# A change to a kernel

A Trainium2 kernel in raw Bass. Each change is traced through the code before it is run; then its result is given, and at the end why.

## The inputs

From the reference program:

~~~python
kernel_name = 'mk_seq_postln_d1_jaxref_r8_70a0e4'
~~~

The reference program's inputs, by name, type and shape:

~~~text
L0_attn_states: float32 [8, 256, 128]
L0_attn_Wq: float32 [128, 1024]
L0_attn_bq: float32 [1024]
L0_attn_Wk: float32 [128, 1024]
L0_attn_bk: float32 [1024]
L0_attn_Wv: float32 [128, 1024]
L0_attn_bv: float32 [1024]
L0_attn_Wo: float32 [1024, 128]
L0_attn_bo: float32 [128]
L0_ffn_centroids: float32 [8, 128]
L0_ffn_ln_g: float32 [8, 128]
L0_ffn_ln_b: float32 [8, 128]
L0_ffn_w1: float32 [8, 512, 128]
L0_ffn_b1: float32 [8, 512]
L0_ffn_w2: float32 [8, 128, 512]
L0_ffn_b2: float32 [8, 128]
~~~

## The kernel

This version passes the check below. Parts that the changes do not touch are left out, as marked.

~~~python
import math
from contextlib import ExitStack
import concourse.bass as bass
from concourse import mybir
from concourse.alu_op_type import AluOpType as ALU
ACT = mybir.ActivationFunctionType
AX = mybir.AxisListType
F32 = mybir.dt.float32
F32R = mybir.dt.float32r
BF16 = mybir.dt.bfloat16
F16 = mybir.dt.float16
I32 = mybir.dt.int32
U32 = mybir.dt.uint32
P = 128
EPS = 1e-5
BLOCK_TILES = 4
BLOCK = BLOCK_TILES * P
# ... lines 18 to 24 left out
def value_units(k):
    if k < 0:
        return (0, 1)
    if k < 5:
        return ((2, 3), (4,), (5,), (6,), (7, 8))[k]
    return (k + 4,)
def bank_plan(groups):
    last = groups // 8 - 1
    plan = [("q", 0), ("k", 0)] + [("v", m) for m in value_units(-1)]
    for k in range(groups):
# ... lines 35 to 38 left out
        plan += [("v", m) for m in value_units(k) if m < groups]
# ... lines 40 to 51 left out
WORK_BANKS = 2
# ... lines 53 to 55 left out
def attention_moe(nc, x, Wq, bq, Wk, bk, Wv, bv, Wo, bo, cen, ln_g, ln_b, w1, b1, w2, b2, out):
    B, S, D = x.shape
    HD = Wq.shape[1]
# ... lines 59 to 61 left out
    C = HD // P
    BLOCKS = N // BLOCK
# ... lines 64 to 66 left out
    WBC = F + FK + 2
    SLOTS = E * N + PAD_TILES * P
    assert (S, D, DH * 2, C, BLOCK) == (2 * P, P, P, 8, 2 * S)
    slots = nc.dram_tensor("slots", [SLOTS, ROW], F32, kind="Internal").ap()
    x_rows = x.rearrange("b s d -> (b s) d")
    out_rows = out.rearrange("b s d -> (b s) d")
    with ExitStack() as ctx:
        def sb(name, shape, dt=F32):
            return ctx.enter_context(nc.sbuf_tensor(name, shape, dt))
        def sem(name):
            return ctx.enter_context(nc.semaphore(name))
        ps_scores = ctx.enter_context(nc.psum_tensor("ps_scores", [P, 3, 512], F32))
        ps_ctx = ctx.enter_context(nc.psum_tensor("ps_ctx", [P, 2, 512], F32))
        ps_work = ctx.enter_context(nc.psum_tensor("ps_work", [P, WORK_BANKS, 512], F32))
        ps_proj = ctx.enter_context(nc.psum_tensor("ps_proj", [P, 512], F32))
        EX = BLOCK_TILES * DV
        beside = ps_ctx[:, :, EX:EX + P]
        beside_aff = ps_ctx[:, 0, EX + P:EX + P + BLOCK_TILES * E]
        beside_rank = ps_ctx[:, 1, EX + P:EX + P + BLOCK_TILES * E]
        ps_down = [ps_scores[:, 2, 0:D], ps_proj[:, 0:D]]
# ... lines 87 to 93 stand in the diff
        upto = sb("upto", [P, E, E])
        tile_ids = sb("tile_ids", [P, TILES])
# ... lines 96 to 102 stand in the diff
        xT_lo = sb("xT_lo", [P, 2, BLOCK], F32R)
        w_hi = [sb(f"w_hi{n}", [P, HD], F32R) for n in range(4)]
        w_lo = [sb(f"w_lo{n}", [P, HD], F32R) for n in range(4)]
        w2T = sb("w2T", [P, E * F])
        qT, kT, v32 = (w2T[:, n * 2 * BLOCK:(n + 1) * 2 * BLOCK].rearrange("p (a c) -> p a c", a=2) for n in range(3))
        v_hi = sb("v_hi", [P, BLOCK_TILES, 2 * C, DV], F16)
        v_lo = sb("v_lo", [P, BLOCK_TILES, 2 * C, DH], F16)
        p_hi = sb("p_hi", [P, 2, 3 * BLOCK], F16)
        p_lo = sb("p_lo", [P, 2, 3 * BLOCK], F16)
        log_factor = sb("log_factor", [P, 1])
        probs = sb("probs", [P, 2, 3 * BLOCK])
        rden = sb("rden", [P, 2, BLOCK_TILES, 1])
        ctxn = sb("ctxn", [P, 2, BLOCK_TILES, 2, DH])
# ... lines 116 to 122 stand in the diff
        squares = sb("squares", [P, 2, BLOCK_TILES, 1])
        roots = sb("roots", [P, 2, BLOCK_TILES, 1])
        rvar = sb("rvar", [P, BLOCK_TILES, 1])
        inner = sb("inner", [P, BLOCK_TILES, 1])
        minus_half = sb("minus_half", [P, 2, BLOCK_TILES, 1])
        ones32 = sb("ones32", [P, P])
        gate = sb("gate", [P, BLOCK_TILES, 1])
        both = sb("both", [P, BLOCK_TILES, 1])
        pay = sb("pay", [P, BLOCK_TILES, ROW])
        pay_last = sb("pay_last", [P, BLOCK_TILES, ROW])
        yT = sb("yT", [P, 2, BLOCK])
        cenT = sb("cenT", [P, E])
        aff = sb("aff", [P, BLOCK_TILES, E])
        top = sb("top", [P, BLOCK_TILES, 1])
        best = sb("best", [P, BLOCK_TILES, E])
        best_id = sb("best_id", [P, BLOCK_TILES, E])
        first = sb("first", [P, BLOCK_TILES, 1])
        exp_neg = sb("exp_neg", [P, BLOCK_TILES, 1])
        exp_one = sb("exp_one", [P, BLOCK_TILES, 1])
        chosen = sb("chosen", [P, BLOCK_TILES, E], BF16)
# ... lines 143 to 152 left out
        stage = wb[:, 0:4 * HD]
# ... lines 154 to 170 left out
            return free[side][:, at:taken[side]].rearrange("p (a d) -> p a d", a=parts)
        wst = over_weights(0, RING, WBC)
        xx = over_weights(0, RING, D)
        fin = over_weights(0, RING, D)
        xg = over_weights(1, LOADS, ROW)
        hin = over_weights(1, 2, P)
        hT = over_weights(1, 2, FK * P)
        fy = over_weights(1, 2, D)
        fz = over_weights(1, 2, D)
        sd3 = sb("sd3", [P, 2, 1])
        st3 = sb("st3", [P, 2, 6])
        mv3 = sb("mv3", [P, 2, 2])
        rs3 = sb("rs3", [P, 2, 1])
        eps = sb("eps", [P, 1])
        consts_ready = sem("consts_ready")
        memset_done = sem("memset_done")
        ident_ready = sem("ident_ready")
        w_hi_ready = [[sem(f"w_hi_ready{n}_{h}") for h in range(2)] for n in range(3)]
        wout_hi_ready = sem("wout_hi_ready")
        x_loaded = [sem(f"x_loaded{n}") for n in range(2)]
# ... lines 191 to 198 stand in the diff
        first_x_turned = sem("first_x_turned")
        small_ready = sem("small_ready")
        slots_filled = sem("slots_filled")
# ... lines 202 to 208 stand in the diff
        work_filled = [sem(f"work_filled{b}") for b in range(WORK_BANKS)]
        work_drained = [sem(f"work_drained{b}") for b in range(WORK_BANKS)]
        scores_ready = sem("scores_ready")
        head_scored = sem("head_scored")
        exp_done = sem("exp_done")
        probs_masked = sem("probs_masked")
# ... lines 215 to 220 stand in the diff
        xT_split = sem("xT_split")
        yT_ready = sem("yT_ready")
        xsum_ready = sem("xsum_ready")
        aff_taken = sem("aff_taken")
        pay_ready = sem("pay_ready")
        cT_hi_ready = sem("cT_hi_ready")
        proj_filled = sem("proj_filled")
        proj_drained = sem("proj_drained")
        var_ready = sem("var_ready")
        rstd_ready = sem("rstd_ready")
        mvout_ready = sem("mvout_ready")
        sdout_ready = sem("sdout_ready")
        top_ready = sem("top_ready")
        expneg_ready = sem("expneg_ready")
        chosen_ready = sem("chosen_ready")
        seen_ready = sem("seen_ready")
        slot_ready = sem("slot_ready")
        scatter_begun = sem("scatter_begun")
        scattered = sem("scattered")
        turned = sem("turned")
# ... lines 241 to 256 left out
        GROUPS = 8 * BLOCKS
        plan = bank_plan(GROUPS)
        slots_of = slot_plan(BLOCKS)
        slots_before = [sum(len(v) for at, v in slots_of.items() if at < k) for k in range(GROUPS + 1)]
        place_in_plan = {what: at for at, what in enumerate(plan)}
        def work(kind, n):
            at = place_in_plan[(kind, n)]
            return at % WORK_BANKS, at // WORK_BANKS + 1
        def wait(eng, s, value):
            if value > 0:
                eng.wait_ge(s, value)
        def table_row(n, engine, most, tiles=TILES):
            _, values = nc.values_load_multi_w_load_instructions(
                table[0:1, n, 0:tiles], engines=(engine,), min_val=0, max_val=most,
                skip_runtime_bounds_check_because="the table's values are clamped to the experts' and slots' ranges")
            return values
        BQ, BK, BO, B1, LG, LB, CEN = 0, C, 2 * C, 2 * C + 1, 2 * C + 1 + E * FK, 2 * C + 1 + E * FK + E, 2 * C + 1 + E * FK + 2 * E
        SMALL = CEN + E
        N_SMALL = 5
        HALF = HD // 2
        block = ctx.enter_context(nc.Block())
        @block.sync
        def _(sp):
            x_tiles = x_rows.rearrange("(t p) d -> p t d", p=P)
            sp.dma_start(x_all[:, 0:BLOCK_TILES, :], x_tiles[:, 0:BLOCK_TILES, :]).then_inc(x_loaded[0], 16)
            for h in range(2):
                if h == 1:
                    sp.wait_ge(memset_done, 1)
                    for row, n, src in ((BO, 1, bo.rearrange("(c p) -> c p", p=P)), (B1, E * FK, b1.rearrange("e (k p) -> (e k) p", p=P)),
                                        (LG, E, ln_g), (LB, E, ln_b), (CEN, E, cen)):
                        sp.dma_start(small_rows[row:row + n, :], src).then_inc(small_loaded, 16)
# ... lines 288 to 295 stand in the diff
            sp.wait_ge(exp_done, 2)
            sp.dma_start(w1n[:].rearrange("p (e k) d -> p e k d", e=E),
                         w1.rearrange("e (k p) d -> p e k d", p=P)).then_inc(wffn_loaded, 16)
            sp.dma_start(w2n[:], w2.rearrange("e d f -> d e f")).then_inc(wffn_loaded, 16)
            sp.dma_start(b2_all[:].rearrange("p e d -> p (e d)"),
                         b2.rearrange("e d -> (e d)").partition_broadcast(P)).then_inc(wffn_loaded, 16)
            sp.wait_ge(consts_ready, 1)
            tiles = SLOTS // P
            per = tiles // 4
            view = slots.rearrange("(n p) c -> p n c", p=P)
            for n in range(4):
                sp.dma_start(view[:, n * per:(n + 1) * per, :],
                             fill[:].unsqueeze(1).broadcast_to([P, per, ROW])).then_inc(slots_filled, 16)
            sp.wait_ge(table_ready, 1)
            experts = table_row(0, mybir.EngineType.SP, E - 1)
            def load_weights(j):
                if j >= RING:
                    sp.wait_ge(hT_ready, FK * (j - RING + 1))
                sp.dma_start(wst[:, j % RING, :], wb[:, bass.ds(experts[j] * WBC, WBC)]).then_inc(wst_loaded[j % RING], 16)
            def load_rows(j):
                if j >= LOADS:
                    sp.wait_ge(stored[j % LOADS], 16 * (j // LOADS))
                sp.dma_start(xg[:, j % LOADS, :], slots[bass.ds(rows[j], P), :]).then_inc(slots_loaded[j % LOADS], 16)
            sp.wait_ge(turn_drained, 2 * E)
            load_weights(0)
            load_weights(1)
            rows = table_row(1, mybir.EngineType.SP, SLOTS - P)
            sp.wait_ge(scattered, 16 * BLOCKS * BLOCK_TILES)
            for j in range(2, TILES):
                load_weights(j)
                if j + 2 < TILES:
                    load_rows(j + 2)
        @block.gpsimd
        def _(pool):
            count = [0]
            def link(ins):
                count[0] += 1
                ins.then_inc(pool_step, 1)
                pool.wait_ge(pool_step, count[0])
            pool.memset(small_rows[:], 0.0).then_inc(memset_done, 1)
# ... lines 336 to 342 stand in the diff
            link(pool.memset(ones[:], 1.0))
            link(pool.affine_select(out=before[:], in_=ones[:], compare_op=ALU.is_gt, fill=0.0, base=0,
                                    pattern=[[1, P]], channel_multiplier=-1))
            pool.iota(region[:], pattern=[[N, E]], base=0, channel_multiplier=0, allow_small_or_imprecise_dtypes=True)
            pool.iota(ids_below[:], pattern=[[1, E]], base=-E, channel_multiplier=0, allow_small_or_imprecise_dtypes=True)
            pool.iota(thresholds[:], pattern=[[P, 16]], base=0, channel_multiplier=0, allow_small_or_imprecise_dtypes=True)
            pool.iota(tile_ids[:], pattern=[[1, TILES]], base=0, channel_multiplier=0, allow_small_or_imprecise_dtypes=True)
            pool.iota(token_f[:], pattern=[[P, BLOCK_TILES]], base=0, channel_multiplier=1, allow_small_or_imprecise_dtypes=True)
            link(pool.memset(upto[:], 1.0))
            link(pool.affine_select(out=upto[:], in_=upto[:], compare_op=ALU.is_ge, fill=0.0, base=0,
                                    pattern=[[1, E], [-1, E]], channel_multiplier=0))
            link(pool.memset(v_hi[:, :, :, DH:DV], VALUE_FACTOR))
            link(pool.memset(log_factor[:], math.log(PROB_FACTOR)))
            link(pool.memset(pay[:], 0.0))
            link(pool.memset(pay_last[:], 0.0))
# ... lines 358 to 364 stand in the diff
                    pool.wait_ge(exp_done, 2 * g + part + 1)
                    v = probs[:, par, start:end].rearrange("p (n q) -> p n q", q=step)[:, :, 0:P]
                    pool.affine_select(out=v, in_=v, compare_op=ALU.is_ge, fill=0.0, base=0,
                                       pattern=[[0, 4], [1, P]], channel_multiplier=-1).then_inc(probs_masked, 1)
            def root(b):
                pool.wait_ge(var_ready, b + 1)
                pool.tensor_tensor(roots[:], squares[:], minus_half[:], ALU.pow).then_inc(rstd_ready, 1)
            def sum_xT(b):
                wait(pool, aff_taken, b - 1)
                pool.wait_ge(xT_split, 2 * (b + 1))
                pool.tensor_tensor(yT[:, b % 2, :], xT_hi[:, b % 2, :].bitcast(F32), xT_lo[:, b % 2, :].bitcast(F32),
                                   ALU.add).then_inc(xsum_ready, 1)
            def add_attn(b):
                pool.wait_ge(xsum_ready, b + 1)
                pool.wait_ge(proj_drained, b + 1)
                pool.tensor_tensor(yT[:, b % 2, :], yT[:, b % 2, :], aT[:], ALU.add).then_inc(yT_ready, 1)
            def scatter(b, t):
                if b == 0 and t == 0:
                    pool.wait_ge(slots_filled, 64)
                pool.wait_ge(slot_ready, b + 1)
# ... lines 385 to 388 left out
            for k in range(GROUPS):
# ... lines 390 to 399 left out
            for t in range(BLOCK_TILES):
                scatter(BLOCKS - 2, t)
            root(BLOCKS - 1)
            for t in range(BLOCK_TILES):
                scatter(BLOCKS - 1, t)
                if t == 2:
                    pool.nop().then_inc(scatter_begun, 1)
            for j in range(TILES):
                pool.wait_ge(fin_ready, j + 1)
                pool.indirect_dma_start(out_rows, bass.IndirectOffsetOnAxis(
                    ap=xg.bitcast(U32)[:, j % LOADS, TOKEN:TOKEN + 1], axis=0), fin[:, j % RING, :], None,
                    bounds_check=N - 1, oob_is_err=False).then_inc(stored[j % LOADS], 16)
            for q in range(LOADS):
                pool.wait_ge(stored[q], 16 * len(range(q, TILES, LOADS)))
        @block.scalar
        def _(act):
            def tanh_qk(g):
                for kind, dst, base in (("q", qT, BQ), ("k", kT, BK)):
                    b, n = work(kind, g)
                    act.wait_ge(work_filled[b], n)
                    act.activation(dst[:, g % 2, :], ps_work[:, b, :], ACT.Tanh,
# ... lines 421 to 429 stand in the diff
                for cols in (slice(0, 2 * BLOCK), slice(2 * BLOCK, 3 * BLOCK)):
                    act.activation(probs[:, g % 2, cols], ps[:, cols], ACT.Exp, scale=DH ** -0.5,
                                   bias=log_factor[:]).then_inc(exp_done, 1)
            def high_probs(g):
                for part, cols in enumerate((slice(0, 2 * BLOCK), slice(2 * BLOCK, 3 * BLOCK))):
                    act.wait_ge(probs_masked, 2 * g + part + 1)
                    act.copy(p_hi[:, g % 2, cols], probs[:, g % 2, cols]).then_inc(p_hi_ready, 1)
            def high_ctx(g):
                b, n = work("ctxT", g)
                act.wait_ge(work_filled[b], n)
                act.copy(cT_hi[:, g % 2, :], ps_work[:, b, :]).then_inc(cT_hi_ready, 1)
            def tanh_out(b):
                act.wait_ge(proj_filled, b + 1)
                act.activation(aT[:], ps_proj[:], ACT.Tanh, bias=small[:, BO:BO + 1]).then_inc(proj_drained, 1)
            def exp_gate(blk):
                act.wait_ge(top_ready, blk + 1)
                act.activation(exp_neg[:], gate[:], ACT.Exp, scale=-1.0).then_inc(expneg_ready, 1)
            def high_weights(n, h):
                at = n * HD + h * HALF
                act.wait_ge(wqkv_loaded[n][h], 16)
                act.copy(w_hi[n][:, h * HALF:(h + 1) * HALF], stage[:, at:at + HALF]).then_inc(w_hi_ready[n][h], 1)
# ... lines 451 to 462 left out
            act.wait_ge(consts_ready, 2)
            for m in value_units(-1):
# ... lines 465 to 469 left out
            for k in range(GROUPS):
# ... lines 471 to 474 left out
                if k + 1 < GROUPS:
                    tanh_qk(k + 1)
                if k == GROUPS - 1:
# ... lines 478 to 480 left out
                if k < GROUPS - 1:
# ... lines 482 to 484 left out
                for m in value_units(k):
                    if m < GROUPS:
                        tanh_v(m)
                if k == 0:
                    act.wait_ge(wout_loaded, 16)
                    act.copy(w_hi[3][:], stage[:, 3 * HD:4 * HD]).then_inc(wout_hi_ready, 1)
            high_ctx(GROUPS - 2)
# ... lines 492 to 498 left out
            high_ctx(GROUPS - 1)
# ... lines 500 to 520 left out
                        xg[:, j % LOADS, BACK:BACK + 1]).then_inc(twice_ready, 1)
            def deviation(j):
                act.wait_ge(mvout_ready, j + 1)
                act.activation(sd3[:, j % 2, :], mv3[:, j % 2, 1:2], ACT.Sqrt, bias=eps[:]).then_inc(sdout_ready, 1)
            for j in range(TILES + 3):
                if j < TILES:
                    relu(j)
                    twice(j)
                if 2 <= j < TILES + 2:
                    deviation(j - 2)
        @block.vector
        def _(dve):
            links = [0]
            def link(ins):
                links[0] += 1
                ins.then_inc(dve_step, 1)
                dve.wait_ge(dve_step, links[0])
            def low_weights(n, h):
                at = n * HD + h * HALF
                dve.wait_ge(w_hi_ready[n][h], 1)
# ... lines 541 to 551 stand in the diff
            def split_first_xT():
                dve.wait_ge(first_x_turned, 1)
                split_xT(0, ps_proj[:], slice(0, BLOCK)).then_inc(xT_split, 2)
            def split_xT_beside(blk, h):
                src = beside
                wait(dve, xsum_ready, blk - 1)
                hi, lo = (w[:, blk % 2, h * 2 * P:(h + 1) * 2 * P].rearrange("p (a c) -> p a c", a=2)
                          for w in (xT_hi, xT_lo))
                link(dve.tensor_copy(hi, src))
                dve.tensor_tensor(lo, src, hi, ALU.subtract).then_inc(beside_drained, 1)
                dve.sem_inc(xT_split, 1)
            def normalise(g):
                dve.wait_ge(ctx_ready, g + 1)
                c = ps_ctx[:, :, 0:BLOCK_TILES * DV].rearrange("p h (t e) -> p h t e", e=DV)
                link(dve.reciprocal(rden[:], c[:, :, :, DH:DV]))
                dve.tensor_tensor(ctxn[:, g % 2].rearrange("p t h d -> p h t d"), c[:, :, :, 0:DH],
                                  rden[:].broadcast_to([P, 2, BLOCK_TILES, DH]), ALU.mult).then_inc(ctx_normed, 1)
            def low_probs(g, part):
                cols = (slice(0, 2 * BLOCK), slice(2 * BLOCK, 3 * BLOCK))[part]
                dve.wait_ge(p_hi_ready, 2 * g + part + 1)
# ... lines 572 to 580 stand in the diff
                                         op0=ALU.mult, op1=ALU.subtract).then_inc(v_split, 1)
            def low_ctx(g):
                b, n = work("ctxT", g)
                dve.wait_ge(cT_hi_ready, g + 1)
                dve.tensor_tensor(cT_lo[:, g % 2, :], ps_work[:, b, :], cT_hi[:, g % 2, :],
                                  ALU.subtract).then_inc(work_drained[b], 1)
            def stats_of(tiles):
                for t in tiles:
                    last = dve.bn_stats(stats[:, t, :], y[:, t, :])
                return last
            def moments():
                for t in range(BLOCK_TILES):
                    last = dve.bn_aggr(mv[:, t, :], stats[:, t, :])
                link(last)
                var = mv[:, :, 1:2]
                link(dve.tensor_scalar(squares[:, 0], var, EPS, None, ALU.add))
                dve.reciprocal(rvar[:], squares[:, 0])
                link(dve.scalar_tensor_tensor(out=inner[:], in0=squares[:, 0], scalar=EPS, in1=var, op0=ALU.mult,
                                              op1=ALU.add))
                dve.tensor_tensor(squares[:, 1], inner[:], rvar[:], ALU.mult).then_inc(var_ready, 1)
            def residual_beside(blk, h):
                at = blk * BLOCK_TILES + 2 * h
                link(dve.tensor_tensor(y[:, 2 * h:2 * h + 2, :], beside, x_all[:, at:at + 2, :], ALU.add))
                dve.sem_inc(beside_drained, 1)
# ... lines 605 to 607 left out
            def last_residual():
                blk = BLOCKS - 1
                b, n = work("attn", blk)
                dve.wait_ge(work_filled[b], n)
                dve.tensor_tensor(y[:].rearrange("p t d -> p (t d)"), ps_work[:, b, :],
                                  x_all[:, blk * BLOCK_TILES:(blk + 1) * BLOCK_TILES, :].rearrange("p t d -> p (t d)"),
                                  ALU.add).then_inc(work_drained[b], 1)
                dve.wait_ge(work_drained[b], n)
            def layer_norm_1(blk):
                dve.wait_ge(rstd_ready, blk + 1)
                wait(dve, scattered, 16 * BLOCK_TILES * blk)
# ... lines 619 to 621 left out
            def normed_rows(tiles, rows=pay):
                for t in tiles:
                    last = dve.tensor_scalar(rows[:, t, 0:D], y[:, t, :], mv[:, t, 0:1], both[:, t, :],
                                             ALU.subtract, ALU.mult)
# ... lines 626 to 629 left out
            def centre_centroids():
                dve.scalar_tensor_tensor(out=cenT[:], in0=beside_aff[:, 0:E], scalar=-1.0 / D, in1=cenT[:],
                                         op0=ALU.mult, op1=ALU.add).then_inc(beside_drained, 1)
            def take_aff_beside(blk):
                link(dve.tensor_copy(aff[:], beside_aff.rearrange("p (t e) -> p t e", e=E)))
                dve.sem_inc(beside_drained, 1)
                dve.sem_inc(aff_taken, 1)
# ... lines 637 to 646 left out
            def last_choice():
                b, n = work("aff", BLOCKS - 1)
                dve.wait_ge(work_filled[b], n)
                src = ps_work[:, b, 0:BLOCK_TILES * E].rearrange("p (t e) -> p t e", e=E)
                link(dve.tensor_reduce(top[:], src, AX.X, ALU.max))
                link(dve.tensor_tensor(best[:], src, top[:].broadcast_to([P, BLOCK_TILES, E]), ALU.is_ge))
                dve.sem_inc(work_drained[b], 1)
# ... lines 654 to 657 left out
            def add_region(src):
                link(dve.tensor_tensor(slot8[:], src.rearrange("p (t e) -> p t e", e=E),
                                       region[:].unsqueeze(1).broadcast_to([P, BLOCK_TILES, E]), ALU.add))
            def take_ranks_beside(blk):
                add_region(beside_rank)
                dve.sem_inc(beside_drained, 1)
            def take_ranks(blk):
                b, n = work("rank", blk)
                dve.wait_ge(work_filled[b], n)
                add_region(ps_work[:, b, 0:BLOCK_TILES * E])
                dve.sem_inc(work_drained[b], 1)
            def place(blk):
                dve.wait_ge(expneg_ready, blk + 1)
                link(dve.tensor_scalar(exp_one[:], exp_neg[:], 1.0, None, ALU.add))
                dve.reciprocal(pay[:, :, ALPHA:ALPHA + 1], exp_one[:])
                dve.tensor_copy(pay[:].bitcast(I32)[:, :, TOKEN:TOKEN + 1], token_f[:]).then_inc(pay_ready, 1)
                dve.tensor_scalar(token_f[:], token_f[:], float(BLOCK), None, ALU.add)
            def place_slots(blk):
                link(dve.tensor_tensor(slot8c[:], slot8[:], chosen[:], ALU.mult))
                link(dve.tensor_reduce(slot_f[:], slot8c[:], AX.X, ALU.add))
                dve.tensor_copy(slot_i[:, blk % 2, :].unsqueeze(2), slot_f[:]).then_inc(slot_ready, 1)
                if blk < BLOCKS - 1:
                    link(dve.tensor_reduce(block_sum[:], chosen[:].rearrange("p t e -> p e t"), AX.X, ALU.add))
                    dve.tensor_tensor(seen[:].unsqueeze(2), seen[:].unsqueeze(2), block_sum[:], ALU.add).then_inc(seen_ready, 1)
# ... lines 682 to 696 stand in the diff
            dve.memset(seen[:], 0.0).then_inc(seen_ready, 1)
            def drain_beside(k):
                for kind, b, h in slots_of.get(k, ()):
                    if kind == "xT":
                        split_xT_beside(b, h)
                    elif kind == "attn":
                        residual_beside(b, h)
                    elif kind == "csum":
                        centre_centroids()
                    elif kind == "aff":
                        take_aff_beside(b)
                    else:
                        take_ranks_beside(b)
            dve.wait_ge(x_loaded[1], 16)
            for k in range(GROUPS):
                i, s = k % 8, k // 8
                if k >= 1:
                    normalise(k - 1)
# ... lines 715 to 727 stand in the diff
                if s >= 1 and i == 4:
                    layer_norm_1(s - 1)
                if s >= 1 and i == 5:
                    choose(s - 1)
                    scale_gate(s - 1)
                if 1 <= s < BLOCKS - 1 and i == 7:
                    place(s - 1)
                    place_slots(s - 1)
            low_ctx(GROUPS - 2)
            normalise(GROUPS - 1)
            place(BLOCKS - 2)
            place_slots(BLOCKS - 2)
            low_ctx(GROUPS - 1)
            wbv = wb[:].rearrange("p (e c) -> p e c", e=E)
            dve.tensor_copy(wbv[:, :, F:F + FK], small[:, B1:B1 + E * FK].rearrange("p (e k) -> p e k", e=E))
            dve.tensor_copy(wbv[:, :, F + FK:F + FK + 1], small[:, LG:LG + E].unsqueeze(2))
            dve.tensor_copy(wbv[:, :, F + FK + 1:F + FK + 2], small[:, LB:LB + E].unsqueeze(2))
            dve.tensor_copy(pay_last[:].bitcast(I32)[:, :, TOKEN:TOKEN + 1], token_f[:])
            dve.wait_ge(xsum_ready, BLOCKS)
            dve.wait_ge(proj_drained, BLOCKS)
            dve.tensor_tensor(yT[:, (BLOCKS - 1) % 2, :], yT[:, (BLOCKS - 1) % 2, :], aT[:], ALU.add).then_inc(yT_ready, 1)
# ... lines 749 to 759 left out
            link(dve.tensor_scalar(exp_one[:], exp_neg[:], 1.0, None, ALU.add))
            dve.reciprocal(pay_last[:, :, ALPHA:ALPHA + 1], exp_one[:]).then_inc(pay_ready, 1)
            normed_rows((2, 3), pay_last).then_inc(pay_ready, 1)
            b, n = work("count", 0)
            dve.wait_ge(work_filled[b], n)
            link(dve.tensor_copy(n_e[:], ps_work[:, b, 0:E]))
            link(dve.tensor_tensor(over[:], n_e[:].unsqueeze(2).broadcast_to([P, E, 16]),
                                   thresholds[:].unsqueeze(1).broadcast_to([P, E, 16]), ALU.is_gt))
            link(dve.tensor_reduce(tiles_e[:].unsqueeze(2), over[:], AX.X, ALU.add))
            dve.tensor_scalar(jump[:], tiles_e[:], -float(P), float(N), ALU.mult, ALU.add)
            link(dve.tensor_tensor(ends8[:], upto[:], tiles_e[:].unsqueeze(1).broadcast_to([P, E, E]), ALU.mult))
            link(dve.tensor_reduce(ends[:].unsqueeze(2), ends8[:], AX.X, ALU.add))
# ... lines 772 to 775 left out
            dve.tensor_reduce(exp_of[:].unsqueeze(2), past[:], AX.X, ALU.add)
            link(dve.tensor_reduce(skipped[:].unsqueeze(2), past_t[:], AX.X, ALU.add))
            dve.tensor_scalar(table[:, 0, 0:TILES], exp_of[:], float(E - 1), None, ALU.min)
            link(dve.tensor_tensor(table[:, 1, 0:TILES], row_of[:], skipped[:], ALU.add))
            dve.sem_inc(table_ready, 1)
            def scale_in(j):
# ... lines 782 to 784 left out
                dve.tensor_scalar(hin[:, p, :], ps_work[:, p, 0:P], w[:, F + FK:F + FK + 1],
                                  w[:, F + FK + 1:F + FK + 2], ALU.mult, ALU.add).then_inc(hin_ready, 1)
            dve.wait_ge(table_ready, 1)
            experts = table_row(0, mybir.EngineType.DVE, E - 1)
            def add_b2(j):
                e = experts[j]
                dve.wait_ge(f_filled, j + 1)
                dve.tensor_tensor(fy[:, j % 2, :], ps_down[j % 2],
                                  b2_all[:].rearrange("p e d -> p (e d)")[:, bass.ds(e * D, D)],
                                  ALU.add).then_inc(f_drained, 1)
            def residual(j):
                dve.wait_ge(f_drained, j + 1)
                dve.wait_ge(twice_ready, j + 1)
                dve.scalar_tensor_tensor(out=fz[:, j % 2, :], in0=fy[:, j % 2, :],
                                         scalar=xg[:, j % LOADS, ALPHA:ALPHA + 1], in1=xx[:, j % RING, :],
                                         op0=ALU.mult, op1=ALU.add).then_inc(fz_ready, 1)
# ... lines 801 to 809 left out
            def norm_out(j):
# ... lines 811 to 814 left out
                dve.tensor_scalar(fin[:, j % RING, :], fz[:, p, :], mv3[:, p, 0:1], rs3[:, p, :], ALU.subtract,
# ... lines 816 to 822 left out
        def _(pe):
            def fill_work(kind, n):
                b, n = work(kind, n)
                wait(pe, work_drained[b], n - 1)
                return b
            def drained(kind, n):
                b, n = work(kind, n)
                pe.wait_ge(work_drained[b], n)
            def transposes(b, tiles):
                for t in range(BLOCK_TILES):
                    last = pe.transpose(ps_work[:, b, t * P:(t + 1) * P], tiles[t], ident[:])
                last.then_inc(work_filled[b], 1)
            def product3(o, lhs, rhs, start=True, stop=True):
                pe.matmul(o, lhs[0], rhs[0], start=start, stop=False)
                pe.matmul(o, lhs[0], rhs[1], start=False, stop=False)
                return pe.matmul(o, lhs[1], rhs[0], start=False, stop=stop)
            def turn_first_x():
                pe.wait_ge(x_loaded[0], 16)
                for t in range(BLOCK_TILES):
                    last = pe.transpose(ps_proj[:, t * P:(t + 1) * P], x_all[:, t, :], ident[:])
                last.then_inc(first_x_turned, 1)
            def project_qk(g):
                blk, i = g // 8, g % 8
                if i == 0:
                    pe.wait_ge(xT_split, 2 * (blk + 1))
                for w, kind in enumerate(("q", "k")):
                    if g in (0, 4):
                        pe.wait_ge((wq_split, wk_split)[w], 1 + g // 4)
                    b = fill_work(kind, g)
                    cols = slice(i * P, (i + 1) * P)
                    product3(ps_work[:, b, :], (w_hi[w][:, cols], w_lo[w][:, cols]),
                             (xT_hi[:, blk % 2, :], xT_lo[:, blk % 2, :])).then_inc(work_filled[b], 1)
            def project_v(m):
# ... lines 856 to 871 stand in the diff
                def second_tile(hh, bb):
                    rows, o, at = slice(hh * DH, (hh + 1) * DH), bb * S + P, hh * S + bb * P
                    return pe.matmul(ps_scores[:, 2, at:at + P], kT[rows, par, o:o + P], qT[rows, par, o:o + P],
                                     start=True, stop=True)
                def first_tiles(hh, bb):
                    rows, o = slice(hh * DH, (hh + 1) * DH), bb * S
                    return pe.matmul(ps_scores[:, hh, o:o + S], kT[rows, par, o:o + P], qT[rows, par, o:o + S],
                                     start=True, stop=True)
                second_tile(0, 0)
                first_tiles(1, 0)
                second_tile(0, 1).then_inc(head_scored, 1)
                first_tiles(1, 1)
                first_tiles(0, 0)
                pe.wait_ge(head_scored, g + 1)
                second_tile(1, 0)
                first_tiles(0, 1)
                second_tile(1, 1).then_inc(scores_ready, 1)
            def contexts(g):
                pair, par = g % 8, g % 2
                if pair % 4 == 0:
                    pe.wait_ge(v_split, g // 4 * 4 + 4)
                pe.wait_ge(probs_ready, 2 * (g + 1))
                wait(pe, beside_drained, slots_before[g + 1])
                wait(pe, ctx_normed, g)
                for bb in range(2):
                    for hh in range(2):
                        h = 2 * pair + hh
                        first, second = hh * BLOCK + bb * S, 2 * BLOCK + hh * S + bb * P
                        for qt, kt, at in ((0, 0, first), (1, 0, first + P), (1, 1, second)):
                            cols, tok = slice(at, at + P), 2 * bb + kt
                            o = ps_ctx[:, hh, (2 * bb + qt) * DV:(2 * bb + qt + 1) * DV]
                            pe.matmul(o, p_hi[:, par, cols], v_hi[:, tok, h, :], start=(kt == 0), stop=False)
                            pe.matmul(o[:, 0:DH], p_hi[:, par, cols], v_lo[:, tok, h, :], start=False, stop=False)
                            last = pe.matmul(o, p_lo[:, par, cols], v_hi[:, tok, h, :], start=False,
# ... lines 906 to 913 left out
            def project_out(g):
                blk, c = g // 8, g % 8
                if g == 0:
                    pe.wait_ge(wout_split, 1)
                if c == 0:
                    wait(pe, proj_drained, blk)
                drained("ctxT", g)
                cols = slice(c * P, (c + 1) * P)
                last = product3(ps_proj[:], (w_hi[3][:, cols], w_lo[3][:, cols]),
                                (cT_hi[:, g % 2, :], cT_lo[:, g % 2, :]), start=(c == 0), stop=(c == C - 1))
                if c == C - 1:
                    last.then_inc(proj_filled, 1)
# ... lines 926 to 961 left out
            def last_affinities(blk):
                pe.wait_ge(yT_ready, blk + 1)
                b = fill_work("aff", blk)
                affinities(blk, ps_work[:, b, 0:BLOCK_TILES * E]).then_inc(work_filled[b], 1)
            def last_ranks(blk):
                pe.wait_ge(chosen_ready, blk + 1)
                pe.wait_ge(seen_ready, blk + 1)
                b = fill_work("rank", blk)
                ranks(ps_work[:, b, 0:BLOCK_TILES * E]).then_inc(work_filled[b], 1)
            pe.wait_ge(ident_ready, 1)
            for n in range(WARM_MATMULS):
                pe.matmul(ps_scores[:, 0, 0:P], ident[:], ident[:], start=True, stop=True)
            turn_first_x()
            pe.wait_ge(qk_bias_loaded, 32)
            pe.transpose(ps_ctx[:, 0, 0:2 * C], small_rows[0:2 * C, :], ident[0:2 * C, 0:2 * C]).then_inc(small_turned, 1)
            for n in range(KEEP_WARM):
                pe.matmul(ps_scores[:, 0, 0:P], ident[:], ident[:], start=True, stop=True)
            project_qk(0)
            for m in value_units(-1):
                project_v(m)
            pe.wait_ge(small_loaded, 16 * N_SMALL)
            pe.transpose(ps_ctx[:, 1, 0:P], small_rows[:], ident[:]).then_inc(small_turned, 1)
# ... lines 984 to 991 stand in the diff
                    if k == 1:
                        pe.wait_ge(small_ready, 2)
# ... lines 994 to 999 stand in the diff
            def turn_weights(n):
                pe.wait_ge(exp_done, 2 * GROUPS)
                if n >= 3:
                    pe.wait_ge(turn_drained, n - 2)
                for k in range(FK):
                    src = w1n[:, n * FK + k, :] if n < E else w2n[:, n - E, k * P:(k + 1) * P]
                    last = pe.transpose(ps_scores[:, n % 3, k * P:(k + 1) * P], src, ident[:])
                last.then_inc(turned, 1)
            turn_ctx(GROUPS - 2)
            pe.wait_ge(wffn_loaded, 48)
            for n in range(0, 3):
                turn_weights(n)
            contexts(GROUPS - 1)
            project_out(GROUPS - 3)
            turn_ctx(GROUPS - 1)
            project_out(GROUPS - 2)
            turn_weights(3)
            project_out(GROUPS - 1)
            for n in range(4, 6):
# ... lines 1019 to 1026 left out
            pe.matmul(ps_work[:, b, 0:E], ones[:], seen[:], start=True, stop=False)
            for t in range(BLOCK_TILES):
                last = pe.matmul(ps_work[:, b, 0:E], ones[:], chosen[:, t, :], start=False, stop=(t == BLOCK_TILES - 1))
            last.then_inc(work_filled[b], 1)
# ... lines 1031 to 1037 left out
            def turn_n(j):
# ... lines 1039 to 1041 left out
                pe.transpose(ps_work[:, j % 2, 0:P], xg[:, j % LOADS, 0:D], ident[:]).then_inc(nT_filled, 1)
# ... lines 1043 to 1092 left out
~~~

## The check

Each version is built for the chip and then run in the instruction-level simulator with its race detector on. The run must end, and the outputs must be finite and agree with the reference within bounds. A version can fail by a data race, a semaphore race, a deadlock, NaN or inf, wrong values, a read of memory that it has not written, or a refusal by the build. The simulator fills memory that was never written with NaN and refuses most reads of bytes that still belong to an earlier tile.

## Change 1, to the kernel above

~~~diff
--- before.py
+++ after.py
@@ -87,7 +87,6 @@
         ident = sb("ident", [P, P])
         before = sb("before", [P, P], BF16)
         ones = sb("ones", [P, P], BF16)
-        ones_rows = sb("ones_rows", [P, P], F32R)
         region = sb("region", [P, E])
         ids_below = sb("ids_below", [P, E])
         thresholds = sb("thresholds", [P, 16])
@@ -96,7 +95,8 @@
         fill = sb("fill", [P, ROW])
         small_rows = sb("small_rows", [P, P])
         small = sb("small", [P, P])
-        bv_parts = sb("bv_parts", [P, HD], F32R)
+        bv_all = sb("bv_all", [P, HD])
+        v_sum = sb("v_sum", [P, 2, 512])
         b2_all = sb("b2_all", [P, E, D])
         x_all = sb("x_all", [P, N // P, D])
         xT_hi = sb("xT_hi", [P, 2, BLOCK], F32R)
@@ -116,7 +116,6 @@
         cT_hi = sb("cT_hi", [P, 2, BLOCK], F32R)
         cT_lo = sb("cT_lo", [P, 2, BLOCK], F32R)
         aT = sb("aT", [P, BLOCK])
-        bv_row = sb("bv_row", [1, HD])
         y = sb("y", [P, BLOCK_TILES, D])
         stats = sb("stats", [P, BLOCK_TILES, 6])
         mv = sb("mv", [P, BLOCK_TILES, 2])
@@ -191,8 +190,7 @@
         wqkv_loaded = [[sem(f"wqkv_loaded{n}_{h}") for h in range(2)] for n in range(3)]
         wout_loaded = sem("wout_loaded")
         qk_bias_loaded = sem("qk_bias_loaded")
-        bv_loaded = sem("bv_loaded")
-        bv_cleared = sem("bv_cleared")
+        bv_loaded = [sem(f"bv_loaded{n}") for n in range(2)]
         small_loaded = sem("small_loaded")
         wffn_loaded = sem("wffn_loaded")
         small_turned = sem("small_turned")
@@ -202,7 +200,6 @@
         wq_split = sem("wq_split")
         wk_split = sem("wk_split")
         wv_split = sem("wv_split")
-        bv_split = sem("bv_split")
         wout_split = sem("wout_split")
         pool_step = sem("pool_step")
         dve_step = sem("dve_step")
@@ -215,6 +212,7 @@
         p_hi_ready = sem("p_hi_ready")
         probs_ready = sem("probs_ready")
         v_split = sem("v_split")
+        v_tanh = sem("v_tanh")
         ctx_ready = sem("ctx_ready")
         ctx_normed = sem("ctx_normed")
         beside_drained = sem("beside_drained")
@@ -288,8 +286,8 @@
                 for n, w in enumerate((Wq, Wk, Wv)):
                     at = n * HD + h * HALF
                     sp.dma_start(stage[:, at:at + HALF], w[:, h * HALF:(h + 1) * HALF]).then_inc(wqkv_loaded[n][h], 16)
-                    if h == 0 and n == 1:
-                        sp.dma_start(bv_row[:], bv.rearrange("(o n) -> o n", o=1)).then_inc(bv_loaded, 16)
+                sp.dma_start(bv_all[:, h * HALF:(h + 1) * HALF],
+                             bv[h * HALF:(h + 1) * HALF].partition_broadcast(P)).then_inc(bv_loaded[h], 16)
             sp.dma_start(stage[:, 3 * HD:4 * HD].rearrange("p (c d) -> p c d", c=C),
                          Wo.rearrange("(c p) d -> p c d", p=P)).then_inc(wout_loaded, 16)
             sp.dma_start(x_all[:, BLOCK_TILES:, :], x_tiles[:, BLOCK_TILES:, :]).then_inc(x_loaded[1], 16)
@@ -336,7 +334,6 @@
             link(pool.memset(ident[:], 0.0))
             pool.affine_select(out=ident[:], in_=ident[:], compare_op=ALU.not_equal, fill=1.0, base=0,
                                pattern=[[-1, P]], channel_multiplier=1).then_inc(ident_ready, 1)
-            pool.memset(bv_parts[:].bitcast(F32), 0.0).then_inc(bv_cleared, 1)
             link(pool.memset(fill[:], 0.0))
             link(pool.iota(fill[:].bitcast(I32)[:, TOKEN:TOKEN + 1], pattern=[[0, 1]], base=N, channel_multiplier=1))
             pool.nop().then_inc(consts_ready, 1)
@@ -358,7 +355,6 @@
             link(pool.memset(minus_half[:], -0.5))
             link(pool.memset(ones32[:], 1.0))
             link(pool.memset(eps[:], EPS))
-            link(pool.memset(ones_rows[:].bitcast(F32), 1.0))
             pool.nop().then_inc(consts_ready, 1)
             def mask(g, par):
                 for part, (start, end, step) in enumerate(((0, 2 * BLOCK, S), (2 * BLOCK, 3 * BLOCK, P))):
@@ -421,9 +417,9 @@
                                    bias=small[:, base + g % 8:base + g % 8 + 1]).then_inc(work_drained[b], 1)
             def tanh_v(m):
                 b, n = work("v", m)
-                act.wait_ge(work_filled[b], n)
+                act.wait_ge(work_drained[b], n)
                 wait(act, v_split, m - 1)
-                act.activation(v32[:, m % 2, :], ps_work[:, b, :], ACT.Tanh).then_inc(work_drained[b], 1)
+                act.activation(v32[:, m % 2, :], v_sum[:, m % 2, :], ACT.Tanh).then_inc(v_tanh, 1)
             def exp_scores(g):
                 act.wait_ge(scores_ready, g + 1)
                 ps = ps_scores[:].rearrange("p b c -> p (b c)")
@@ -541,11 +537,15 @@
                 dve.tensor_tensor(w_lo[n][:, h * HALF:(h + 1) * HALF], stage[:, at:at + HALF],
                                   w_hi[n][:, h * HALF:(h + 1) * HALF],
                                   ALU.subtract).then_inc((wq_split, wk_split, wv_split)[n], 1)
-            def split_bv(h):
-                cols = slice(h * HALF, (h + 1) * HALF)
-                link(dve.tensor_copy(bv_parts[0:1, cols], bv_row[:, cols]))
-                dve.tensor_tensor(bv_parts[32:33, cols], bv_row[:, cols], bv_parts[0:1, cols],
-                                  ALU.subtract).then_inc(bv_split, 1)
+            def add_bv(m):
+                b, n = work("v", m)
+                half = m % 8 // 4
+                if m in (0, 4):
+                    dve.wait_ge(bv_loaded[half], 16)
+                dve.wait_ge(work_filled[b], n)
+                wait(dve, v_tanh, m - 1)
+                dve.tensor_tensor(v_sum[:, m % 2, :], ps_work[:, b, :], bv_all[:, half * 512:(half + 1) * 512],
+                                  ALU.add).then_inc(work_drained[b], 1)
             def split_xT(blk, src, cols):
                 link(dve.tensor_copy(xT_hi[:, blk % 2, cols], src))
                 return dve.tensor_tensor(xT_lo[:, blk % 2, cols], src, xT_hi[:, blk % 2, cols], ALU.subtract)
@@ -572,9 +572,8 @@
                 dve.tensor_tensor(p_lo[:, g % 2, cols], probs[:, g % 2, cols], p_hi[:, g % 2, cols],
                                   ALU.subtract).then_inc(probs_ready, 1)
             def split_v(m):
-                b, n = work("v", m)
                 t, heads = m % 4, slice(m % 8 // 4 * C, (m % 8 // 4 + 1) * C)
-                dve.wait_ge(work_drained[b], n)
+                dve.wait_ge(v_tanh, m + 1)
                 src, hi = v32[:, m % 2, :].rearrange("p (h d) -> p h d", d=DH), v_hi[:, t, heads, 0:DH]
                 link(dve.tensor_scalar(hi, src, VALUE_FACTOR, None, ALU.mult))
                 dve.scalar_tensor_tensor(out=v_lo[:, t, heads, :], in0=src, scalar=VALUE_FACTOR, in1=hi,
@@ -682,15 +681,13 @@
             split_first_xT()
             low_weights(0, 0)
             low_weights(1, 0)
-            dve.wait_ge(bv_cleared, 1)
-            dve.wait_ge(bv_loaded, 16)
-            split_bv(0)
             low_weights(2, 0)
+            add_bv(0)
             low_weights(0, 1)
+            add_bv(1)
             low_weights(1, 1)
             for m in value_units(-1):
                 split_v(m)
-            split_bv(1)
             low_weights(2, 1)
             dve.wait_ge(small_ready, 2)
             dve.tensor_copy(cenT[:], small[:, CEN:CEN + E])
@@ -715,13 +712,19 @@
                     drain_beside(k)
                 if 2 <= k < GROUPS - 1:
                     low_ctx(k - 2)
+                if k >= 6:
+                    for m in value_units(k - 1):
+                        if m < GROUPS:
+                            split_v(m)
                 low_probs(k, 0)
                 low_probs(k, 1)
                 if k == GROUPS - 1:
                     low_ctx(k - 2)
                 for m in value_units(k):
                     if m < GROUPS:
-                        split_v(m)
+                        add_bv(m)
+                        if k < 5:
+                            split_v(m)
                 if k == 0:
                     dve.wait_ge(wout_hi_ready, 1)
                     dve.tensor_tensor(w_lo[3][:], stage[:, 3 * HD:4 * HD], w_hi[3][:], ALU.subtract).then_inc(wout_split, 1)
@@ -856,16 +859,12 @@
                 blk, t, half = m // 8, m % 4, m % 8 // 4
                 if m in (0, 4):
                     pe.wait_ge(wv_split, 1 + half)
-                    pe.wait_ge(bv_split, 1 + half)
-                if m == 0:
-                    pe.wait_ge(consts_ready, 2)
                 if m % 8 == 0:
                     pe.wait_ge(xT_split, 2 * (blk + 1))
                 b = fill_work("v", m)
                 toks, cols = slice(t * P, (t + 1) * P), slice(half * 512, (half + 1) * 512)
-                pe.matmul(ps_work[:, b, :], ones_rows[:], bv_parts[:, cols], start=True, stop=False)
                 product3(ps_work[:, b, :], (xT_hi[:, blk % 2, toks], xT_lo[:, blk % 2, toks]),
-                         (w_hi[2][:, cols], w_lo[2][:, cols]), start=False).then_inc(work_filled[b], 1)
+                         (w_hi[2][:, cols], w_lo[2][:, cols])).then_inc(work_filled[b], 1)
             def scores(g):
                 drained("k", g)
                 par = g % 2
@@ -984,8 +983,6 @@
             for k in range(GROUPS):
                 i, s = k % 8, k // 8
                 scores(k)
-                if k >= 3:
-                    project_out(k - 3)
                 if k + 1 < GROUPS:
                     project_qk(k + 1)
                 if k >= 1:
@@ -994,6 +991,8 @@
                     contexts(k - 1)
                 if k >= 2:
                     turn_ctx(k - 2)
+                if k >= 3:
+                    project_out(k - 3)
                 for m in value_units(k):
                     if m < GROUPS:
                         project_v(m)
~~~

### Trace

1. The diff, hunk by hunk.
- Tiles: `ones_rows`, `bv_parts` and `bv_row` go; `bv_all` [P, HD] and `v_sum` [P, 2, 512], both F32, arrive.
- Semaphores: `bv_loaded` becomes two; `bv_cleared` and `bv_split` go; `v_tanh` arrives.
- sync: one broadcast DMA of bv per half, after that half's three weight loads.
- gpsimd: two memsets go.
- scalar: `tanh_v` waits on `work_drained`, reads `v_sum`, increments `v_tanh`.
- vector: `split_bv` gives way to `add_bv`; `split_v` waits on `v_tanh`; prologue and loop order change; from k = 6 `split_v` runs one trip late.
- tensor: bias matmul and the `bv_split` and `consts_ready` waits leave `project_v`; `project_out(k - 3)` moves from after `scores(k)` to after `turn_ctx(k - 2)`.

2. Space and shapes. C is 8 and P is 128, so HD is 1024 and HALF is 512. Removed per partition: 512 + 4096 + 4096 = 8704 bytes, since a [1, N] tile still takes its bytes on every partition. Added: 4096 + 4096 = 8192. The total shrinks by 512 bytes. `add_bv` has one PSUM input, one SBUF input and an fp32 SBUF output, all [P, 512]. The Trainium skill's page on PSUM allows VectorE one tensor input from PSUM, so the operands are legal.

3. Is `bv_all` written before it is read? Columns 0 to 511 carry `bv_loaded[0]`, waited to 16 at m = 0; columns 512 to 1023 carry `bv_loaded[1]`, waited at m = 4. Each semaphore has one DMA. The only reader is the vector engine, so m = 8 (half 0) and m = 12 (half 1) inherit those waits.

4. Accumulation start. `product3` now takes its default `start=True` on its first matmul and accumulates twice. The sum is x·Wv with no stale bits, and the bias is added in fp32. Value and layout agree with the old row bias.

5. Bank counters. The printed head of the plan gives q0 bank 0 use 1, k0 bank 1 use 1, v0 bank 0 use 2, v1 bank 1 use 2. `add_bv(0)` waits `work_filled[0]` at 2 and raises `work_drained[0]` to 2. Increments of `work_drained` come from scalar and vector, but each fill waits for n - 1 and each drain waits for its fill, so they form a chain. `tanh_v` waiting for n has one possible n-th increment.

6. Reuse of `v_sum` and `v32`. `add_bv(2)` writes `v_sum` half 0 after `v_tanh` ≥ 1, which is `tanh_v(0)` complete. `tanh_v(2)` writes `v32` half 0 after `v_split` ≥ 1, which is `split_v(0)` complete, its first operation being linked. `split_v(m)` waits `v_tanh` ≥ m + 1. The same rule covers m = 9 and the last m.

7. Is each unit split exactly once? k = 0 to 4 adds and splits 2..8. k = 5 adds 9 and splits nothing. k = 6 splits `value_units(5)` = 9, then adds 10. The last unit GROUPS - 1 is added at GROUPS - 5 and split at GROUPS - 4. None is lost or repeated, and `v_split` stays in order.

8. Are values ready for `contexts`, and not overwritten early? `contexts(8)` waits `v_split` ≥ 12; `split_v(11)` is at vector k = 8, while `contexts(8)` is at tensor k = 9. `split_v(8)` replaces heads of groups 0 to 3 at k = 4, after `normalise(3)` waited `ctx_ready` ≥ 4. `split_v(12)` at k = 9 comes after `normalise(7)`. The later place only widens that margin.

9. Cycle around a middle trip, k = 6. Vector: `split_v(9)` needs `tanh_v(9)`, from scalar's trip 5. `add_bv(10)` needs `project_v(10)`, at the end of tensor trip 6, whose inputs come from earlier vector work. `tanh_v(10)` needs `add_bv(10)` and `v_split` ≥ 9, reached at vector k = 4. Scalar's `high_probs` call is unseen, but nothing printed after `tanh_v` feeds `low_probs`, and the old vector queue already put `low_probs(k)` before `split_v`. No cycle here.

10. Prologue. Vector issues `add_bv(0)`, `low_weights(0, 1)`, `add_bv(1)`, `low_weights(1, 1)`. `tanh_v(1)` now needs `add_bv(1)`, which sits behind `w_hi_ready[0][1]`. If scalar ran `high_weights(0, 1)` after `tanh_v(1)`, that would be a cycle. The scalar loop body there is left out; the interleaving fits a scalar loop that alternates the two, but that is not shown.

11. The removed `consts_ready` wait on tensor. It covered `ones_rows`, but also ordered the writes of `v_hi`'s factor column, `ones`, `before` and `ones32`. Scalar still waits `consts_ready` at 2 before `tanh_v(0)`. `scores(1)` waits for the drain of k1, done by scalar in trip 0 after that wait, so trip 1's fill and `contexts(0)` are ordered. `turn_first_x` and `scores(0)` use none of those tiles. That closes the removed wait.

12. The moved `project_out`: is `cT_hi[g % 2]` overwritten too soon? `high_ctx(g)` waits for `turn_ctx(g)` in trip g + 2; `project_out(g - 2)` is now at the end of trip g + 1, earlier on the queue. The Trainium skill's TensorE page says matmuls complete in program order, so that reader has finished. `cT_lo` follows through `cT_hi_ready`.

13. Can the move close a cycle? `project_out(7)` fills `ps_proj` for block 0 at k = 10, now behind `project_qk(11)`, the beside fills, `contexts(9)` and `turn_ctx(8)`. If scalar calls `tanh_out(0)` in trip 10 before `tanh_qk(11)`, or a beside "attn" slot falls at k = 10, the queues block each other. The scalar lines, the slot plan and `write_beside` are left out. The printed vector lines put `layer_norm_1` at i = 4, which allows "attn" at 3 and 4, after the move's trip. The next block's c = 0 call waits `proj_drained` at k = 11, one trip on. Printed lines show no cycle.

14. Weighing. Races, counts, space, values and initialisation close on printed lines. The riskiest new access is the `add_bv` write of `v_sum`, closed by `wait(dve, v_tanh, m - 1)`. What remains is a possible deadlock in the prologue order or from the later `project_out`, both depending on unprinted scalar and slot lines. The forecast is a pass, with deadlock the likeliest alternative.

Verdict before the run: it passes the check (chance of passing: 74 in 100).

### Result

The version passed the check.

## Why change 1 passed

A near version failed with a data race:

~~~text
RaceCondition: Single-core race (core 0)
READ(v_sum) without proper synchronization with prior op WRITE(v_sum) which is DVE instruction #6, but this READ is only synchronized with DVE instructions through #5.
Prior Instruction I-1680 : DVE TensorTensor wait:S[work_filled0]>=2 out=[dt.float32@v_sum_set:[[512, 128], [1, 512]]] in=[dt.float32@ps_work_set:[[1024, 128], [1, 512]], dt.float32@bv_all_set:[[1024, 128], [1, 512]]] op=AluOpType.add  update:S[work_drained0]++1
Current Instruction I-867 : ACT Activation wait:S[v_biased]>=1 out=[dt.float32@w2T_set+2048:[[4096, 128], [1, 512]]] in=[dt.float32@v_sum_set:[[512, 128], [1, 512]], 0, 1, 0] func=ActivationFunctionType.Tanh  update:S[v_tanh]++1
~~~

From that version to this one:

~~~diff
--- before.py
+++ after.py
@@ -97,5 +97,5 @@
         small = sb("small", [P, P])
         bv_all = sb("bv_all", [P, HD])
-        v_sum = sb("v_sum", [P, 512])
+        v_sum = sb("v_sum", [P, 2, 512])
         b2_all = sb("b2_all", [P, E, D])
         x_all = sb("x_all", [P, N // P, D])
@@ -201,5 +201,4 @@
         wk_split = sem("wk_split")
         wv_split = sem("wv_split")
-        v_biased = sem("v_biased")
         wout_split = sem("wout_split")
         pool_step = sem("pool_step")
@@ -418,7 +417,8 @@
                                    bias=small[:, base + g % 8:base + g % 8 + 1]).then_inc(work_drained[b], 1)
             def tanh_v(m):
-                act.wait_ge(v_biased, m + 1)
+                b, n = work("v", m)
+                act.wait_ge(work_drained[b], n)
                 wait(act, v_split, m - 1)
-                act.activation(v32[:, m % 2, :], v_sum[:], ACT.Tanh).then_inc(v_tanh, 1)
+                act.activation(v32[:, m % 2, :], v_sum[:, m % 2, :], ACT.Tanh).then_inc(v_tanh, 1)
             def exp_scores(g):
                 act.wait_ge(scores_ready, g + 1)
@@ -544,8 +544,7 @@
                     dve.wait_ge(bv_loaded[half], 16)
                 dve.wait_ge(work_filled[b], n)
-                wait(dve, v_tanh, m)
-                dve.tensor_tensor(v_sum[:], ps_work[:, b, :], bv_all[:, half * 512:(half + 1) * 512],
+                wait(dve, v_tanh, m - 1)
+                dve.tensor_tensor(v_sum[:, m % 2, :], ps_work[:, b, :], bv_all[:, half * 512:(half + 1) * 512],
                                   ALU.add).then_inc(work_drained[b], 1)
-                dve.sem_inc(v_biased, 1)
             def split_xT(blk, src, cols):
                 link(dve.tensor_copy(xT_hi[:, blk % 2, cols], src))
~~~

The easiest break is the new hand-over of `v_sum` from vector to scalar. Here `add_bv` ends its `tensor_tensor` with `.then_inc(work_drained[b], 1)`, and `tanh_v` waits `act.wait_ge(work_drained[b], n)` before reading `v_sum[:, m % 2, :]`. For m = 0 that is bank 0, n = 2. The increment rides on the instruction that writes `v_sum`, so it fires on completion.

The near version had the same `then_inc`, but scalar waited on `v_biased`, raised by a separate `dve.sem_inc(v_biased, 1)`. The message names that pair: I-1680 writes `v_sum` and updates `work_drained0`; I-867 waits `v_biased>=1` and is synchronized only through DVE instruction #5, while the write is #6. The deciding rule is on the Trainium skill's PSUM page: semaphore operations run on the sequencer, which waits only for dispatch of earlier work, while engine-attached updates fire on completion. The message agrees.

Overwriting is held off separately: `wait(dve, v_tanh, m - 1)` with two halves lets `add_bv(2)` write half 0 only after `tanh_v(0)` is complete.

On a chip. No chip run of this version is shown, and a pass in the simulator leaves that open.

The trace in hindsight. The forecast was right. Step 6 closes reuse of `v_sum`, and step 5 counts the `work_drained` values. Neither asks whether the increment that releases `tanh_v` is attached to the writing instruction, which is the near version's fault. Step 14 therefore names the overwrite as the riskiest access and leaves the read after write to step 5's count. Steps 10 and 13 rested on left-out scalar and slot lines; step 9 also left the `high_probs` call unseen. The pass settles all three in the simulator: no deadlock in the prologue, around `split_v`, or from the later `project_out`.

To carry over. When a change inserts a new producer between engines, check that the consumer's semaphore is incremented by the producing instruction itself, by a later compute instruction or a drain of the same engine, or by an instruction of any engine, a `sem_inc` included, that follows a wait on that instruction's completion (or, on the same engine, a drain), as after `link(...)` or as the copy in `high_ctx` does for `low_ctx` in this kernel, and not by a bare `sem_inc` alone; then check the reuse wait against the number of buffers.
